# Cross-attention followed by an eight-expert routed feed-forward layer over 4096 tokens

A Trainium2 kernel in raw Bass, and a series of changes to it. Each change is traced through the code, then its result is given.

The kernel first runs attention over 32 token tiles as a software pipeline: at step `t` each engine works on tiles `t`, `t - 5`, `t - 6` and so on, and the sync engine moves projections, rows and expert matrices by DMA. Tokens are then grouped by expert into 36 slots, three of them mixed, and each slot gathers rows, turns them, multiplies by the two expert matrices and scatters the result. Slots 0 to 7 of the feed-forward pipeline are interleaved with the last attention steps, 34 to 41, and the rest run in a loop that starts at `NEXT` = 8. Every engine executes its own program in order, and named semaphores with running counts order the engines against each other, so a wait is met only if its producer's program can reach the increment.

## The inputs

The reference program's inputs, by name, type and shape:

~~~text
x: float32 [32, 128, 256]
ctx_1024: float32 [32, 128, 256]
L0_xattn_Wq: float32 [256, 256]
L0_xattn_bq: float32 [256]
L0_xattn_Wk: float32 [256, 256]
L0_xattn_bk: float32 [256]
L0_xattn_Wv: float32 [256, 256]
L0_xattn_bv: float32 [256]
L0_xattn_Wd: float32 [256, 256]
L0_xattn_bd: float32 [256]
L0_ffn_w_red: float32 [256, 16]
L0_ffn_wg: float32 [8, 16]
L0_ffn_W1: float32 [8, 256, 512]
L0_ffn_b1: float32 [8, 512]
L0_ffn_W2: float32 [8, 512, 256]
L0_ffn_b2: float32 [8, 256]
~~~

## The kernel

This version passes the check below. Parts that the changes do not touch are left out, as marked.

~~~python
import concourse.bass as bass
from concourse import mybir
from contextlib import ExitStack
P = 128
C = 256
NH = 16
HD = C // NH
NT = 32
NTOK = NT * P
NE = 8
HID = 512
NG = 16
KC = C // P
KH = HID // P
MIX = 3
NS = NT + NE - 1 - MIX
NSP = NS + 1
NL = NE + 1
EXT = C + NL
NB_ = EXT
RS = EXT + 1
ROW = EXT + 2
RX = ROW
EPS = 1e-5
W1W = KC * HID + KH
NB = P // NH
NC_ = NB // 2
NG_ = NH
W3 = 3 * HD
XR = 14
XC = 4
CR = 5
RB = 6
YR = 4
LAGSB = 4
NH2 = NT // 2
R1 = 20
NH1 = R1 // 2
S1 = (R1 * P - NE * (P - 1)) // P + 1
S2 = NS - S1
S2P = S2 + 1
WHOLE = S2 - MIX
UNITS = WHOLE + 2 * MIX
HALF = P // 2
MIX_AT = NS - 3 - MIX
FAR = 64.0 * P
ROUND = 1.5 * 2.0 ** 23 * P
LAST = NT + 9
FIRST = NT + 2
HOLD = NT - CR
ROUTE = R1 + 7
SLOTS_AT = {t: (t - FIRST,) for t in range(FIRST, LAST + 1)}
NEXT = LAST + 1 - FIRST
MATRIX_AT = (21, 23, 25, 27, 27, 29, 29, 31, 31, 32, 32, 33, 33, 33, 34, 34)
B2_IN = 35
B2_PARTS = 2
STEADY = FIRST + 2
FILLS = {7: 10, 32: 5, 33: 5, 35: 6}
FILLS_ROWS = 8
SECOND_AT = NEXT + 6
INVERSE_IN = (NEXT + 3, NEXT + 4)
ROWS_FIRST = 2
DOUBLE = 3
TAKEN_BY_SCALAR = (6, 7, 8, 9, 10, 11)
SCORES_AT = NEXT + 1
LATE_UP = {NEXT - 1: (1,), NEXT: (3,), NEXT + 1: (5,), NEXT + 2: (7,), NEXT + 3: (9,), NEXT + 4: (11,)}
LATE_TURNED = {NEXT - 1: (2,), NEXT: (4,), NEXT + 1: (6,), NEXT + 2: (8,), NEXT + 3: (10,), NEXT + 5: (13,)}
BLOCKS_STEADY, BLOCKS_ROUTING, BLOCKS_DRAIN = 3, 4, 2
TURNED_FIRST = (7, *range(NT, STEADY))
OUTPUT_FIRST = range(NT, STEADY)
PAD_FIRST = range(ROUTE + 1, NT)
SELR = NH2 + 2
SCANNED = 3
RV_COUNTS = SCANNED + 2
PIECES = (("gsub", R1), ("rv_a", RV_COUNTS), ("rv_a", RV_COUNTS + 5), ("rv_a", RV_COUNTS + 8), ("rv_a", RV_COUNTS + 12),
          ("selk_a", 1), ("selk_a", 2))
SEMS = ("ld_xx ld_cc ld_x0 ld_x1 ld_x2 ld_c0 ld_c1 st_q0 st_q1 ld_q0 ld_q1 st_r0 st_r1 st_r2 st_r3 st_r4 ld_wq ld_wkv ld_wd ld_wo ld_g ld_gr ld_gt ld_b ld_bd "
        "ld_bc ld_w1 ld_w2 ld_b2 filled ident iotas const cp mask4 pad0 nmax gpow ctr0 ctr gmm gate gx gxs "
        "wqs wTq gsq nr2 wide qq kv kvad qad xb kx pad qk mx lsub exp sm rsm norm tr_a axv axs pvo oT wd x2 nb gm gsub "
        "scaled score st0 va0 va1 ve rs oh cnt rv selr selp selk invmm texp idg ids yo yb "
        "oh_a cnt_a cnt_r rv_a selr_a selp_a selk_a invmm_a texp_a idg_a taken_a "
        "gat0 gat1 gat2 gat3 gat4 gat5 xg sca0 sca1 sca2 sca3 w1s w1a gT gsum rsc up hid htr second gtr gel down").split()
def live(t):
    return 0 <= t < NT
def slotted(s):
    return 0 <= s < NS
def mixed(s):
    return MIX_AT <= s < MIX_AT + MIX
def column(s):
    return s if s < MIX_AT else s + NS - MIX_AT - MIX if mixed(s) else s - MIX
def units(s):
    return [S1 + WHOLE + 2 * (s - MIX_AT) + h for h in range(2)] if mixed(s) else [column(s)]
def build(nc, x, xc, wkvT, wqT, wdT, Wd, bkvq, bd, bd_col, w_redT, wgT_in, wg, W1b, W2, b2, out):
    f32, bf16, i32 = mybir.dt.float32, mybir.dt.bfloat16, mybir.dt.int32
    ALU, ACT, AX = mybir.AluOpType, mybir.ActivationFunctionType, mybir.AxisListType.X
    qkv_scr = nc.dram_tensor("qkv_scr", [NT // 2, P, NH, 2, W3], f32, kind="Internal").ap()
    row_scr = nc.dram_tensor("row_scr", [NTOK, ROW], f32, kind="Internal").ap()
    es = ExitStack()
    with es:
        def sb(name, shape, dt=f32):
            return es.enter_context(nc.sbuf_tensor(name, shape, dt))
        S = {n: es.enter_context(nc.semaphore(n)) for n in SEMS}
        w1b = sb("w1b", [P, NE, W1W])
        b2b = sb("b2b", [P, NE * C])
        w1f = w1b[:, :, :].rearrange("p e n -> p (e n)")
        w2 = sb("w2", [P, NE * KH * C])
        wA = sb("wA", [P, KC * (3 * C + NL)])
# ... lines 108 to 154 left out
        def bank(name):
            return es.enter_context(nc.psum_tensor(name, [P, 512], f32))
# ... lines 157 to 159 left out
        def fl(t):
            return t[:, :, :].rearrange("p a b -> p (a b)")
# ... lines 162 to 181 left out
        def early(o, *shape):
            t = r0[:, o:o + (shape[0] if len(shape) == 1 else shape[0] * shape[1])]
            return t if len(shape) == 1 else t.rearrange("p (a b) -> p a b", b=shape[1])
        def late(o, *shape):
            t = x1[:, o:o + (shape[0] if len(shape) == 1 else shape[0] * shape[1])]
            return t if len(shape) == 1 else t.rearrange("p (a b) -> p a b", b=shape[1])
# ... lines 188 to 198 left out
        selr = [x0[:, 1152 * k:1152 * (k + 1)].bitcast(bf16).rearrange("p (r n) -> p r n", n=SELR)[:, :, 0:NH2]
                for k in range(2)]
        selk = [x0[:, 2304 + 720 * k:3024 + 720 * k].bitcast(bf16)[:, 0:3 * S2P * NH2]
                .rearrange("p (w k n) -> p w k n", w=3, k=S2P) for k in range(2)]
        key, top, inc = late(0, NT - R1, NE), late(96, NT - R1), late(128, NE, NT)
# ... lines 204 to 213 left out
        yo = [r0[:, RB * ROW + k * C:RB * ROW + (k + 1) * C] for k in range(YR)]
        w1s = [r1[:, k * W1W:(k + 1) * W1W] for k in range(2)]
        hT = [wA[:, k * HID:(k + 1) * HID].rearrange("p (k c) -> p k c", k=KH) for k in range(2)]
        gT = [wA[:, 2 * HID + k * C:2 * HID + (k + 1) * C].rearrange("p (a c) -> p a c", a=KC) for k in range(2)]
        xg = [r0[:, RB * ROW + (YR + 1 + k) * C:RB * ROW + (YR + 2 + k) * C] for k in range(2)]
        yb = [r0[:, RB * ROW + YR * C:RB * ROW + (YR + 1) * C], r1[:, 2 * W1W:2 * W1W + C]]
        gsum = [sb(f"gsum{k}", [P, 1])[:, :] for k in range(2)]
        rsc = [sb(f"rsc{k}", [P, 1])[:, :] for k in range(2)]
        bH = [bKV, bL]
        second1 = [x0[:, W1W * j:W1W * (j + 1)] for j in range(MIX)]
        first_bias = [x0[:, W1W * MIX + KH * j:W1W * MIX + KH * (j + 1)] for j in range(MIX)]
        second2 = [fl(xt)[:, KH * C * j:KH * C * (j + 1)] for j in range(MIX)]
        def spread(in_):
            return in_.unsqueeze(2).broadcast_to((P, NG_, NC_, HD))
        def quarter(t):
            return t.rearrange("p (g c i) -> p g c i", g=NG_, c=NC_)
        mask_k = mask4[:, :].unsqueeze(1).unsqueeze(3).broadcast_to((P, NG_, NC_, HD))
        def sync_setup(eng):
            eng.dma_start(wT[:, :, 2 * C:3 * C], wqT).then_inc(S["ld_wq"], 16)
            eng.dma_start(wT[:, :, 0:2 * C], wkvT).then_inc(S["ld_wkv"], 16)
            eng.dma_start(bqkv[:, :, :].rearrange("p k c -> p (k c)"), bkvq.broadcast_to((P, 3 * C))
                          ).then_inc(S["ld_b"], 16)
        def sync_setup_output(eng):
            eng.dma_start(wst, Wd.rearrange("(a p) c -> p a c", p=P)).then_inc(S["ld_wo"], 16)
            eng.dma_start(wD[:, :, 0:C], wdT).then_inc(S["ld_wd"], 16)
            eng.dma_start(bdb[:, 0:C], bd.rearrange("(o n) -> o n", o=1).broadcast_to((P, C))).then_inc(S["ld_bd"], 16)
            eng.dma_start(bdm, bd_col).then_inc(S["ld_bc"], 16)
        def expert(eng, m):
            n = m % NE
            if m < NE:
                eng.dma_start(w1b[:, n, :], W1b[n]).then_inc(S["ld_w1"], 16)
            else:
                eng.dma_start(w2[:, n * KH * C:(n + 1) * KH * C], W2[n]).then_inc(S["ld_w2"], 16)
        def sync_x(eng, n):
            if n < NT:
                if n >= XR:
                    eng.wait_ge(S["x2"], n - XR + 2)
                eng.dma_start(xt[:, n % XR:n % XR + 2, 0:C], x[n // 2]).then_inc(S[f"ld_x{n // 2 % 3}"], 16)
        def sync_xc(eng, c):
            if c < NT:
                if c >= XC:
                    eng.wait_ge(S["qq"], c - XC + 2)
                eng.dma_start(xcT[:, c % XC:c % XC + 2, :, :], xc[c // 2]).then_inc(S[f"ld_c{c // 2 % 2}"], 16)
        def sync_inputs(eng):
            eng.wait_ge(S["ld_xx"], 16)
            sync_xc(eng, 2)
            sync_x(eng, 2)
            eng.wait_ge(S["ld_x0"], 16)
            sync_setup_output(eng)
            sync_x(eng, 4)
        def sync_row(eng, g):
            if live(g):
                eng.wait_ge(S["nb"], g + 1)
                eng.wait_ge(S["score"], g + 1)
                eng.dma_start(row_scr[g * P:(g + 1) * P, :], cat[g % CR][:, 0:ROW]).then_inc(S[f"st_r{g % CR}"], 16)
        def sync_matrices(eng, t):
            for m in range(2 * NE):
                if MATRIX_AT[m] == t:
                    expert(eng, m)
        def sync_attention(eng):
            sync_inputs(eng)
            for t in range(LAST + 2):
                p = t // 2
                if live(t) and t % 2 == 1:
                    eng.wait_ge(S["qad"], t + 1)
                    eng.dma_start(qkv_scr[p], qkv[p % 2][:, :, :, :]).then_inc(S[f"st_q{p % 2}"], 16)
                    sync_xc(eng, t + 3)
                    sync_x(eng, t + 5)
                    sync_matrices(eng, t)
                sync_row(eng, t - 10)
                if live(t) and t % 2 == 1:
                    eng.wait_ge(S[f"st_q{p % 2}"], (p // 2 + 1) * 16)
                    if p > 1:
                        eng.wait_ge(S["kx"], t - 3)
                        eng.wait_ge(S["pad"], t - 3)
                    for h in range(2):
                        eng.dma_start(ql[p % 2][64 * h:64 * (h + 1), :, :, :],
                                      qkv_scr[p].rearrange("(h c g) x w d -> h x c g (w d)", h=2, c=NC_)[h]
                                      ).then_inc(S[f"ld_q{p % 2}"], 16)
                if not live(t) or t % 2 == 0:
                    sync_matrices(eng, t)
                m = t - B2_IN
                if 0 <= m < B2_PARTS:
                    if m == 0:
                        eng.wait_ge(S["gxs"], 1)
                    h = NE * C // B2_PARTS
                    eng.dma_start(b2b[:, m * h:(m + 1) * h], b2.rearrange("e c -> (e c)").rearrange("(o n) -> o n", o=1)
                                  [:, m * h:(m + 1) * h].broadcast_to((P, h))).then_inc(S["ld_b2"], 16)
        def pool_setup(eng):
            eng.memset(ident[:, :], 0.0).then_inc(S["filled"], 1)
            eng.memset(mean, -1.0 / C)
            eng.memset(gate[:, :, NE:NL], -C ** -1.5)
            eng.memset(half[:, :], -0.5)
            eng.memset(half2[:, :], -0.5)
            eng.memset(half8[:, :], -0.5)
            eng.memset(va[:, :], 0.0)
            eng.memset(ve[:, :], 1.0).then_inc(S["filled"], 1)
            eng.wait_ge(S["filled"], 1)
            eng.affine_select(out=ident[:, :], in_=ident[:, :], compare_op=ALU.not_equal, fill=1.0,
                              base=0, pattern=[[-1, P]], channel_multiplier=1).then_inc(S["ident"], 1)
            eng.iota(io_r1[:, :], [[1, P]], base=0, channel_multiplier=0, allow_small_or_imprecise_dtypes=True)
            eng.iota(io_k1[:, :], [[P, NSP]], base=0, channel_multiplier=0,
                     allow_small_or_imprecise_dtypes=True).then_inc(S["iotas"], 1)
# ... lines 317 to 339 left out
        def pool_norm(eng):
            eng.wait_ge(S["filled"], 2)
            eng.wait_ge(S["nmax"], 1)
            eng.tensor_tensor(nri[:, :], nrm[:, :], half8[:, :], ALU.pow).then_inc(S["gpow"], 1)
# ... lines 344 to 355 left out
        def pool_expand(eng, t, z):
# ... lines 357 to 366 left out
            eng.tensor_tensor(quarter(kx[:, z % 2, :]), spread(ql[z // 2 % 2][:, :, z % 2, 0:HD]), mask_k,
                              ALU.mult).then_inc(S["kx"], 1)
        def pool_attention(eng, bound):
            for t in range(-1, LAST + 1):
# ... lines 371 to 400 left out
                if live(w):
                    eng.wait_ge(S["gm"], w + 1)
                    eng.tensor_scalar(glog[:, w, :], cat[w % CR][:, C:C + NE], gm[:, :], None,
                                      ALU.add).then_inc(S["gsub"], 1)
# ... lines 405 to 407 left out
        def pool_drain(eng, t, z, bound):
            if t == FIRST + 2:
                pool_ffn(eng, t - FIRST, bound)
                eng.wait_ge(S["w1s"], 1)
                pool_expand(eng, t, z)
            else:
                pool_expand(eng, t, z)
                pool_ffn(eng, t - FIRST, bound)
# ... lines 416 to 447 left out
        def pool_end(eng):
            for k in range(YR):
                eng.wait_ge(S[f"sca{k}"], len(range(k, NS, YR)) * 16)
        def vector_setup(eng):
            eng.memset(pad[:, :, :], 0.0).then_inc(S["pad0"], 1)
            eng.wait_ge(S["iotas"], 1)
            for wide, row, n in ((io_r, io_r1, P), (io_k, io_k1, NSP)):
# ... lines 455 to 478 left out
        def shared(s1):
            return s1 + 7 < STEADY
        def blocks(s1):
            if not shared(s1):
                return 0
            t = s1 + 7
            return (BLOCKS_DRAIN if t >= FIRST else BLOCKS_STEADY if t >= NT else
                    BLOCKS_ROUTING if t >= ROUTE or t == 7 else BLOCKS_STEADY)
        def by_vector(s1):
            return sum(1 for s in range(s1 + 1) if blocks(s) < NC_)
        def by_scalar(s1):
            return sum(1 for s in range(s1 + 1) if blocks(s) > 0)
        def expand(eng, s1):
            b = blocks(s1)
            if b < NC_:
                eng.wait_ge(S["tr_a"], s1 + 1)
                if 0 < b and s1 + 7 in TURNED_FIRST:
                    eng.wait_ge(S["axs"], by_scalar(s1))
                if s1 > 0:
                    eng.wait_ge(S["pvo"], s1)
                else:
                    eng.wait_ge(S["mask4"], 1)
                eng.tensor_tensor(quarter(ax[:, :])[:, :, b:, :],
                                  bA[:, 0:C].rearrange("p (g i) -> p g i", g=NG_).unsqueeze(2)
                                  .broadcast_to((P, NG_, NC_ - b, HD)),
                                  mask4[:, b:].unsqueeze(1).unsqueeze(3).broadcast_to((P, NG_, NC_ - b, HD)),
                                  ALU.mult).then_inc(S["axv"], 1)
# ... lines 506 to 532 left out
        def vector_kv(eng, a):
            eng.wait_ge(S["kv"], a + 1)
            if a == 0:
                eng.wait_ge(S["ld_b"], 16)
            if a > 3:
                eng.wait_ge(S[f"st_q{a // 2 % 2}"], a // 4 * 16)
            eng.tensor_tensor(record(a)[:, 0:3:2, :, :], bKV[:, :].rearrange("p (w x c) -> p w x c", w=2, c=HD),
                              bqkv[:, 0:2, :].rearrange("p w (x c) -> p w x c", c=HD), ALU.add).then_inc(S["kvad"], 1)
        def vector_q(eng, a):
            eng.wait_ge(S["qq"], a + 1)
            eng.wait_ge(S["rs"], a + 1)
            eng.scalar_tensor_tensor(record(a)[:, 1, :, :], bQ[:, 0:C].rearrange("p (x c) -> p x c", c=HD),
                                     cat[(a - 10) % CR][:, RX:RX + 1],
                                     bqkv[:, 2, :].rearrange("p (x c) -> p x c", c=HD), ALU.mult, ALU.add)
            if a >= XR:
                eng.wait_ge(S["x2"], a - XR + 1)
            eng.tensor_copy(xt[:, a % XR, C:EXT], bQ[:, C:EXT]).then_inc(S["qad"], 1)
        def vector_attention(eng):
            for t in range(LAST + 1):
# ... lines 552 to 578 left out
                if live(w):
# ... lines 580 to 588 left out
                    eng.tensor_reduce(gm[:, :], cat[w % CR][:, C:C + NE], AX, ALU.max,
                                      negate=True).then_inc(S["gm"], 1)
                if live(s0) and ROUTE < t < STEADY:
                    normed(eng, s0)
                if t == ROUTE + 1:
                    vector_early(eng, 0)
                if live(a) and t >= 7:
                    vector_kv(eng, a)
                    if live(a + 2):
                        vector_stats(eng, a + 2)
                if ROUTE + 1 < t < ROUTE + 7:
                    vector_early(eng, t - ROUTE)
                if live(a) and t >= 7:
                    vector_q(eng, a)
                if t == ROUTE + 1:
                    vector_early(eng, 1)
                if live(s0) and t >= STEADY:
                    normed(eng, s0)
                if t == NT + 8:
                    vector_late(eng, 0)
                for s in SLOTS_AT.get(t, ()):
                    if t > NT + 8:
                        vector_slot(eng, s)
                        continue
                    if s == 1:
                        vector_early(eng, 8)
                    vector_weights(eng, s)
                    if live(s1 + 1) and t + 1 >= STEADY:
                        expand(eng, s1 + 1)
                    if s == 1:
                        vector_early(eng, 9)
                    vector_turned(eng, s)
                    vector_down(eng, s)
        def record(a):
            return qkv[a // 2 % 2][:, :, a % 2, :].rearrange("p x (w c) -> p w x c", c=HD)
        def vector_early(eng, part):
            def after(i_):
                rv_a[0] += 1
                i_.then_inc(S["rv_a"], 1)
                eng.wait_ge(S["rv_a"], rv_a[0])
# ... lines 629 to 661 left out
            if part == 8:
                after(eng.tensor_tensor(tcmp_a, pinc.unsqueeze(1).broadcast_to((P, S1, NE)),
                                        io_k[:, 0:S1, 0:1].broadcast_to((P, S1, NE)), ALU.is_le))
                after(eng.tensor_reduce(tsum_a, tcmp_a, AX, ALU.add))
                eng.tensor_scalar(texp[:, 0:S1], tsum_a, float(NE - 1), None, ALU.min).then_inc(S["texp_a"], 1)
            if part in (5, 6):
                k = part - 5
# ... lines 669 to 686 left out
        def vector_late(eng, part):
            def after(i_):
                rv[0] += 1
                i_.then_inc(S["rv"], 1)
                eng.wait_ge(S["rv"], rv[0])
# ... lines 692 to 749 left out
            if part == 12:
                eng.wait_ge(S["invmm"], 1)
                after(eng.tensor_scalar(inv2, bO[:, 0:S2], -float(P), None, ALU.add))
                after(eng.scalar_tensor_tensor(inv, bO[:, S2P:S2P + S2], float(P), inv2, ALU.mult, ALU.add))
                eng.tensor_scalar(idg[:, S1:NS], inv, 0.0, None, ALU.max).then_inc(S["idg"], 1)
                after(eng.tensor_scalar(emp, bO[:, S2P:S2P + S2], 0.0, float(NTOK + P), ALU.is_equal, ALU.mult))
                eng.tensor_tensor(ids[:, S1:NS], emp, inv, ALU.add).then_inc(S["ids"], 1)
            if part == 13:
                eng.scalar_tensor_tensor(unit, tinc, float(P), delta, ALU.mult, ALU.add)
# ... lines 759 to 766 left out
                after(eng.tensor_reduce(tsum, tcmp, AX, ALU.add))
                eng.tensor_scalar(texp[:, S1:S1 + UNITS], tsum, float(NE - 1), None, ALU.min).then_inc(S["texp"], 1)
        def vector_slot(eng, s):
            vector_weights(eng, s)
# ... lines 771 to 779 left out
        def vector_weights(eng, s):
            n = s - 1
            if n == 0:
                eng.wait_ge(S["texp_a"], 1)
                eng.wait_ge(S["ld_w1"], 16 * NE)
            if n == S1:
                eng.wait_ge(S["texp"], 1)
            if slotted(n):
                held_v[n] = [eng.value_load(texp[0:1, u:u + 1], min_val=0, max_val=NE - 1) for u in units(n)]
                if mixed(n) or n in TAKEN_BY_SCALAR:
                    return
                ex = held_v[n][0]
                if n > 1:
                    eng.wait_ge(S["gel"], n - 1)
                eng.tensor_scalar(w1s[n % 2], w1f[:, bass.ds(ex * W1W, W1W)], 1.0, None,
                                  ALU.mult).then_inc(S["w1s"], 1)
        def vector_turned(eng, s):
            n = s - 1
            if slotted(n):
                eng.wait_ge(S["gtr"], n + 1)
                if n > 1:
                    eng.wait_ge(S["up"], n - 1)
                eng.tensor_copy(gT[n % 2][:, :, :], bT[:, 0:C].rearrange("p (a c) -> p a c", a=KC)).then_inc(S["gT"], 1)
        def vector_hidden(eng, s):
            a = s - 2
            if mixed(a):
                eng.wait_ge(S["up"], a + 1)
                eng.wait_ge(S["gel"], a - 1)
                eng.tensor_copy(w1s[a % 2][:, 0:HID], bH[a % 2][:, :]).then_inc(S["hid"], 1)
        def down_bank(b):
            return bX if b == NS - 1 else bQ
        def vector_down(eng, s):
            b = s - 3
            if b == 0:
                eng.wait_ge(S["ld_b2"], 16 * B2_PARTS)
            if slotted(b):
                k = b % YR
                eng.tensor_reduce(gsum[b % 2], gr[b % RB][:, C:C + NE], AX, ALU.add).then_inc(S["gsum"], 1)
                eng.wait_ge(S["gsum"], b + 1)
                eng.reciprocal(rsc[b % 2], gsum[b % 2]).then_inc(S["rsc"], 1)
                eng.wait_ge(S["rsc"], b + 1)
                for h, eb in enumerate(held_v[b]):
                    n = slice(HALF * h, HALF * (h + 1)) if mixed(b) else slice(0, P)
                    i_ = eng.scalar_tensor_tensor(yb[b % 2][n, :], b2b[n, bass.ds(eb * C, C)], rsc[b % 2][n, :],
                                                  gr[b % RB][n, 0:C], ALU.mult, ALU.add)
                i_.then_inc(S["yb"], 1)
                eng.wait_ge(S["yb"], b + 1)
                if b >= YR:
                    eng.wait_ge(S[f"sca{k}"], b // YR * 16)
                eng.wait_ge(S["down"], b + 1)
                eng.scalar_tensor_tensor(yo[k], down_bank(b)[:, 0:C], rsc[b % 2], yb[b % 2],
                                         ALU.mult, ALU.add).then_inc(S["yo"], 1)
        def moments(eng, w):
            eng.wait_ge(S["rs"], w + 10)
            eng.activation(junk[:, :], cat[w % CR][:, 0:C], ACT.Square, bias=cat[w % CR][:, EXT - 1:EXT],
                           scale=C ** -0.5, accum_out=va[:, 1:2]).then_inc(S["va1"], 1)
        def scalar_attention(eng):
# ... lines 837 to 847 left out
            for t in range(LAST + 1):
                a, z, s0, s1, w, d = t, t - 5, t - 6, t - 7, t - 8, t - 9
                if live(z) and t in PAD_FIRST:
                    scalar_pad(eng, z)
                if live(s1) and t in TURNED_FIRST:
                    scalar_expand(eng, s1)
                if live(s0):
# ... lines 855 to 857 left out
                    eng.activation(pr.rearrange("p (m e j c) -> p m c e j", m=KC, e=2, j=NH),
                                   bL[:, 0:C].rearrange("p (m c e j) -> p m c e j", m=KC, c=NC_, e=2),
                                   ACT.Exp, scale=HD ** -0.5).then_inc(S["exp"], 1)
                if live(s1) and shared(s1) and t not in TURNED_FIRST:
                    scalar_expand(eng, s1)
                if live(z) and t not in PAD_FIRST:
                    scalar_pad(eng, z)
                if t == FIRST + 3:
                    for s in SLOTS_AT[FIRST + 2]:
                        scalar_ffn(eng, s)
                for s in SLOTS_AT.get(t, ()):
                    if s >= ROWS_FIRST:
                        scalar_rows(eng, s)
                        scalar_weights(eng, s)
                if live(s1) and t in OUTPUT_FIRST:
                    scalar_output(eng, s1)
                if live(w):
                    eng.wait_ge(S["gm"], w + 1)
                    moments(eng, w)
                if live(d):
                    scalar_row(eng, t, d)
                if live(s1) and t not in OUTPUT_FIRST:
                    scalar_output(eng, s1)
                for s in SLOTS_AT.get(t, ()):
                    if s < ROWS_FIRST:
                        scalar_rows(eng, s)
                    if t != FIRST + 2:
                        scalar_ffn(eng, s)
        def scalar_scores(eng):
            eng.wait_ge(S["scaled"], CR)
            for d in range(HOLD, NT):
                eng.activation(cat[d % CR][:, C:C + NE], gsc[:, d - HOLD, :], ACT.Exp).then_inc(S["score"], 1)
                eng.wait_ge(S["score"], d + 1)
        def scalar_output(eng, s1):
            eng.wait_ge(S["pvo"], s1 + 1)
            if s1 > 0:
                eng.wait_ge(S["wd"], s1)
            eng.activation(oT[:, :, :].rearrange("p m (i b) -> p m i b", i=NH),
                           bO[:, 0:C].rearrange("p (m b i) -> p m i b", m=KC, i=NH),
                           ACT.Copy).then_inc(S["oT"], 1)
        def scalar_pad(eng, z):
            eng.wait_ge(S[f"ld_q{z // 2 % 2}"], (z // 4 + 1) * 32)
# ... lines 900 to 903 left out
            for h in range(2):
                n = slice(64 * h, 64 * (h + 1))
                i_ = eng.activation(pad[n, z % 3, :].rearrange("p (k g h d) -> p k g h d", k=2, g=NG_, h=2)
                                    [:, :, :, h, :], ql[z // 2 % 2][n, :, z % 2, HD:W3]
                                    .rearrange("p g (k d) -> p k g d", k=2), ACT.Copy)
            i_.then_inc(S["pad"], 1)
        def scalar_row(eng, t, d):
            eng.wait_ge(S["rs"], t + 2)
            r = cat[d % CR][:, RS:RS + 1]
            eng.wait_ge(S["gsub"], d + 1)
            if d < HOLD:
                eng.activation(cat[d % CR][:, C:C + NE], glog[:, d, :], ACT.Exp, scale=r).then_inc(S["score"], 1)
            else:
                eng.activation(gsc[:, d - HOLD, :], glog[:, d, :], ACT.Copy, scale=r).then_inc(S["scaled"], 1)
        def scalar_expand(eng, s1):
            eng.wait_ge(S["tr_a"], s1 + 1)
# ... lines 920 to 929 left out
        def scalar_rows(eng, s):
            n = s - 1
            if slotted(n):
                k = n % RB
                eng.wait_ge(S[f"gat{k}"], (n // RB + 1) * 16)
                if n > 1:
                    eng.wait_ge(S["gtr"], n - 1)
                eng.activation(xg[n % 2], gr[k][:, 0:C], ACT.Identity, bias=gr[k][:, NB_:NB_ + 1],
                               scale=gr[k][:, RS:RS + 1]).then_inc(S["xg"], 1)
        def scalar_second(eng, s):
            j, half = (s - SECOND_AT) // 2, (s - SECOND_AT) % 2
            if 0 <= j < MIX:
                u = units(MIX_AT + j)
                if j == 0 and half == 0:
                    eng.wait_ge(S["texp"], 1)
                    eng.wait_ge(S["idg"], 1)
                    eng.wait_ge(S["x2"], NT)
                if half == 0:
                    e0 = eng.value_load(texp[0:1, u[0]:u[0] + 1], min_val=0, max_val=NE - 1)
                    eng.activation(first_bias[j], w1f[:, bass.ds(e0 * W1W + KC * HID, KH)], ACT.Copy)
                e1 = eng.value_load(texp[0:1, u[1]:u[1] + 1], min_val=0, max_val=NE - 1)
                if half == 0:
                    eng.activation(second1[j], w1f[:, bass.ds(e1 * W1W, W1W)], ACT.Copy)
                else:
                    eng.activation(second2[j], w2[:, bass.ds(e1 * (KH * C), KH * C)], ACT.Copy).then_inc(S["second"], 1)
        def scalar_weights(eng, s):
            n = s - 1
            if n in TAKEN_BY_SCALAR:
                ex = eng.value_load(texp[0:1, n:n + 1], min_val=0, max_val=NE - 1)
                eng.wait_ge(S["gel"], n - 1)
                eng.activation(w1s[n % 2], w1f[:, bass.ds(ex * W1W, W1W)], ACT.Copy).then_inc(S["w1a"], 1)
        def scalar_ffn(eng, s):
            a = s - 2
            if slotted(a):
                eng.wait_ge(S["up"], a + 1)
                if a > 1:
                    eng.wait_ge(S["down"], a - 1)
                if mixed(a):
                    j = a - MIX_AT
                    eng.wait_ge(S["htr"], j + 1)
                    for k in range(KH):
                        for h, b1 in enumerate((first_bias[j], second1[j][:, KC * HID:W1W])):
                            n = slice(HALF * h, HALF * (h + 1))
                            i_ = eng.activation(hT[a % 2][:, k, n], bA[:, k * P + HALF * h:k * P + HALF * (h + 1)],
                                                ACT.Gelu, bias=b1[:, k:k + 1])
                    i_.then_inc(S["gel"], 1)
                    return
                for k in range(KH):
                    i_ = eng.activation(hT[a % 2][:, k, :], bH[a % 2][:, k * P:(k + 1) * P], ACT.Gelu,
                                        bias=w1s[a % 2][:, KC * HID + k:KC * HID + k + 1])
                i_.then_inc(S["gel"], 1)
        def fill(eng, n, bank_=bX):
            for _ in range(n):
                eng.transpose(bank_[:, 0:P], ident[:, :], ident[:, :])
        def tensor_setup(eng):
            eng.wait_ge(S["ident"], 1)
            fill(eng, 16)
            tensor_means(eng)
            fill(eng, 4, bA)
        def tensor_means(eng):
            eng.wait_ge(S["ld_wq"], 16)
            for k in range(KC):
                i_ = eng.matmul(bX[:, 0:C], mean, wT[:, k, 2 * C:3 * C], start=(k == 0), stop=(k == KC - 1))
            i_.then_inc(S["wqs"], 1)
        def tensor_weights(eng):
            eng.wait_ge(S["ctr"], 1)
            eng.wait_ge(S["ld_gt"], 16)
            for k in range(KC):
                i_ = eng.matmul(bY[:, C + k * NE:C + (k + 1) * NE], wrc[0:NG, k, :], wgT[:, :], start=True, stop=True)
            i_.then_inc(S["gmm"], 1)
# ... lines 1000 to 1013 left out
        def logits(eng, out_, stat, moving):
            for q in range(2):
                for m in range(KC):
                    for r in range(4):
                        g = 8 * q + 4 * m + r
                        i_ = eng.matmul(out_[32 * r:32 * (r + 1), m * P:(m + 1) * P]
                                        .rearrange("p (c q j) -> p c q j", c=NC_, q=2)[:, :, q, :],
                                        stat[:, 32 * g:32 * (g + 1)], moving[:, g * 64:(g + 1) * 64],
                                        start=True, stop=True)
            return i_
        def values(eng, out_, stat, moving):
            for q in range(2):
                for m in range(KC):
                    for r in range(4):
                        g = 8 * q + 4 * m + r
                        i_ = eng.matmul(out_[32 * r:32 * (r + 1), m * P + q * 64:m * P + (q + 1) * 64],
                                        stat[:, 32 * g:32 * (g + 1)],
                                        moving[:, (8 * m + 2 * r + q) * 64:(8 * m + 2 * r + q + 1) * 64],
                                        start=True, stop=True)
            return i_
        def tensor_attention(eng):
            for t in range(LAST + 1):
# ... lines 1036 to 1038 left out
                if live(s0):
                    eng.wait_ge(S["kx"], s0 + 1)
                    eng.wait_ge(S["pad"], s0 + 1)
                    if s0 > 0:
                        eng.wait_ge(S["exp"], s0)
                    logits(eng, bL, pad[:, s0 % 3, 0:2 * C], kx[:, s0 % 2, :]).then_inc(S["qk"], 1)
                if t == ROUTE + 2:
                    eng.wait_ge(S["cnt_r"], 1)
# ... lines 1047 to 1074 left out
                if live(s1):
                    if s1 > 0:
                        eng.wait_ge(S["oT"], s1)
                    values(eng, bO, pad[:, s1 % 3, 2 * C:4 * C], ax[:, :]).then_inc(S["pvo"], 1)
                slots = SLOTS_AT.get(t, ())
                for s in slots:
# ... lines 1081 to 1107 left out
        def tensor_turn(eng, t, s1):
            eng.wait_ge(S["norm"], s1 + 1)
            if s1 > 0:
                eng.wait_ge(S["axv"], by_vector(s1 - 1))
                eng.wait_ge(S["axs"], by_scalar(s1 - 1))
            for k in range(KC):
                i_ = eng.transpose(bA[:, k * P:(k + 1) * P], a2[s1 % 2][:, k * P:(k + 1) * P], ident[:, :])
            i_.then_inc(S["tr_a"], 1)
# ... lines 1116 to 1125 left out
        def tensor_counts_a(eng):
            eng.wait_ge(S["oh_a"], 1)
            eng.wait_ge(S["const"], 1)
            eng.matmul(bA[:, C:C + NE * R1], tri[:, :], ohe_a, start=True, stop=True)
            eng.matmul(bY[:, EXT:EXT + NE * R1], ones[:, :], ohe_a, start=True, stop=True).then_inc(S["cnt_a"], 1)
# ... lines 1131 to 1140 left out
        def tensor_counts(eng):
            eng.wait_ge(S["oh"], 1)
            eng.wait_ge(S["x2"], NT)
            eng.wait_ge(S["axv"], by_vector(NT - 1))
            eng.wait_ge(S["axs"], by_scalar(NT - 1))
            eng.matmul(bY[:, 0:NT * NE], tri[:, :], ohe, start=True, stop=True)
            eng.matmul(bA[:, 0:NT * NE], ones[:, :], ohe, start=True, stop=True).then_inc(S["cnt"], 1)
# ... lines 1148 to 1160 left out
        def tensor_up(eng, s):
            a = s - 2
            if slotted(a):
# ... lines 1164 to 1167 left out
                if a > 1:
                    eng.wait_ge(S["gel"], a - 1)
                eng.wait_ge(S["gT"], a + 1)
                if mixed(a):
                    j = a - MIX_AT
                    u = units(a)
                    eng.wait_ge(S["second"], j + 1)
                    e0 = held_t[a] = eng.value_load(texp[0:1, u[0]:u[0] + 1], min_val=0, max_val=NE - 1)
                    for c in range(KC):
                        eng.matmul(bH[a % 2][0:HALF, :], gT[a % 2][:, c, 0:HALF],
                                   w1f[:, bass.ds(e0 * W1W + c * HID, HID)], start=(c == 0), stop=(c == KC - 1))
                        i_ = eng.matmul(bH[a % 2][HALF:P, :], gT[a % 2][:, c, HALF:P],
                                        second1[j][:, c * HID:(c + 1) * HID], start=(c == 0), stop=(c == KC - 1))
                    i_.then_inc(S["up"], 1)
                    return
                if a in TAKEN_BY_SCALAR:
                    eng.wait_ge(S["w1a"], sum(1 for n in TAKEN_BY_SCALAR if n <= a))
                else:
                    eng.wait_ge(S["w1s"], sum(1 for n in range(a + 1) if not mixed(n) and n not in TAKEN_BY_SCALAR))
                for k in range(KH):
                    for c in range(KC):
                        i_ = eng.matmul(bH[a % 2][:, k * P:(k + 1) * P],
                                        w1s[a % 2][:, c * HID + k * P:c * HID + (k + 1) * P],
                                        gT[a % 2][:, c, :], start=(c == 0), stop=(c == KC - 1))
                i_.then_inc(S["up"], 1)
        def tensor_rows(eng, s):
            n = s - 1
            if slotted(n):
                eng.wait_ge(S["xg"], n + 1)
                if n > 0:
                    eng.wait_ge(S["gT"], n)
                for k in range(KC):
                    i_ = eng.transpose(bT[:, k * P:(k + 1) * P], xg[n % 2][:, k * P:(k + 1) * P], ident[:, :])
                i_.then_inc(S["gtr"], 1)
        def tensor_hidden(eng, s):
            a = s - 2
            if mixed(a):
                eng.wait_ge(S["hid"], a - MIX_AT + 1)
                eng.wait_ge(S["gel"], a)
                for k in range(KH):
                    i_ = eng.transpose(bA[:, k * P:(k + 1) * P], w1s[a % 2][:, k * P:(k + 1) * P], ident[:, :])
                i_.then_inc(S["htr"], 1)
        def tensor_down(eng, s):
            b = s - 3
            if b == 0:
                eng.wait_ge(S["texp_a"], 1)
                eng.wait_ge(S["ld_w2"], 16 * NE)
            if b == S1:
                eng.wait_ge(S["texp"], 1)
            if slotted(b):
                if mixed(b):
# ... lines 1219 to 1223 left out
                elif b < NS - 1:
                    eng.wait_ge(S["yo"], b)
                eng.wait_ge(S["gel"], b + 1)
                if mixed(b):
                    for k in range(KH):
                        eng.matmul(bQ[0:HALF, 0:C], hT[b % 2][:, k, 0:HALF],
                                   w2[:, bass.ds(eb * (KH * C) + k * C, C)], start=(k == 0), stop=(k == KH - 1))
                        i_ = eng.matmul(bQ[HALF:P, 0:C], hT[b % 2][:, k, HALF:P],
                                        second2[b - MIX_AT][:, k * C:(k + 1) * C], start=(k == 0), stop=(k == KH - 1))
                    i_.then_inc(S["down"], 1)
                    return
                for k in range(KH):
                    i_ = eng.matmul(down_bank(b)[:, 0:C], hT[b % 2][:, k, :],
                                    w2[:, bass.ds(eb * (KH * C) + k * C, C)],
                                    start=(k == 0), stop=(k == KH - 1))
                i_.then_inc(S["down"], 1)
        rv_a, rv, held_v, held_t = [0], [0], {}, {}
        engines = es.enter_context(nc.Block(no_gpsimd_drain=True))
        @engines.sync
        def _(eng):
            sync_setup(eng)
            sync_attention(eng)
        @engines.gpsimd
        def _(eng):
            pool_setup(eng)
            bound = eng.to_reg(NTOK - 1)
            pool_attention(eng, bound)
            for s in range(NEXT, NS + LAGSB):
                pool_ffn(eng, s, bound)
            pool_end(eng)
        @engines.vector
        def _(eng):
            vector_setup(eng)
            vector_attention(eng)
            for s in range(NEXT, NS + LAGSB):
                vector_slot(eng, s)
        @engines.scalar
        def _(eng):
            scalar_attention(eng)
            for s in range(NEXT, NS + LAGSB):
                if s != SCORES_AT + 1 and not mixed(s - 3):
                    scalar_rows(eng, s)
                scalar_weights(eng, s)
                if mixed(s - 2):
                    scalar_rows(eng, s + 1)
                scalar_ffn(eng, s)
                scalar_second(eng, s)
                if s == SCORES_AT:
                    scalar_rows(eng, s + 1)
                    scalar_scores(eng)
        @engines.tensor
        def _(eng):
            tensor_setup(eng)
            tensor_attention(eng)
            for s in range(NEXT, NS + LAGSB):
                tensor_up(eng, s)
                tensor_rows(eng, s)
                lo = (s - INVERSE_IN[0]) * NH2
                if s in INVERSE_IN:
                    tensor_inverse(eng, lo, lo + NH2 // 2)
                tensor_down(eng, s)
                if s in INVERSE_IN:
                    tensor_inverse(eng, lo + NH2 // 2, lo + NH2)
                tensor_hidden(eng, s)
def laid_out(inputs, np):
    def blocks(w, n):
        return w.reshape(n, P, -1).transpose(1, 0, 2)
    i = {k.replace("L0_xattn_", "").replace("L0_ffn_", ""): np.asarray(v) for k, v in inputs.items()}
    x, ctx = i["x"], i["ctx_1024"]
    def by_channel(w):
        return w.reshape(-1, NH, HD).transpose(0, 2, 1).reshape(-1, C)
# ... lines 1295 to 1314 left out
def kernel(**inputs):
# ... lines 1316 to 1320 left out
    for name, laid in laid_out(inputs, np).items():
        a = np.ascontiguousarray(laid)
        arrays[f"in_{name}"] = a
        args.append(nc.dram_tensor(f"in_{name}", a.shape, mybir.dt.from_np(a.dtype), kind="ExternalInput").ap())
    out = nc.dram_tensor("out", [NTOK, C], mybir.dt.float32, kind="ExternalOutput").ap()
# ... lines 1326 to 1329 left out
~~~

## The check

Each version is built for the chip and then run in the instruction-level simulator with its race detector on. The run must end, and the outputs must be finite and agree with the reference within bounds. A version can fail by a data race (a PSUM bank conflict among them), a semaphore race, a deadlock, NaN or inf, wrong values, a read of memory that it has not written, or a refusal by the build. The simulator fills memory that was never written with NaN and refuses most reads of bytes that still belong to an earlier tile.

## Change 1, to the kernel above

This one passes the check and is taken as given; some later changes start from it.

~~~diff
--- before.py
+++ after.py
@@ -51,7 +51,7 @@
 ROUTE = R1 + 7
 SLOTS_AT = {t: (t - FIRST,) for t in range(FIRST, LAST + 1)}
 NEXT = LAST + 1 - FIRST
-MATRIX_AT = (21, 23, 25, 27, 27, 29, 29, 31, 31, 32, 32, 33, 33, 33, 34, 34)
+MATRIX_AT = (13, 15, 17, 19, 21, 23, 25, 25, 27, 27, 29, 29, 31, 31, 32, 32)
 B2_IN = 35
 B2_PARTS = 2
 STEADY = FIRST + 2
@@ -60,6 +60,8 @@
 SECOND_AT = NEXT + 6
 INVERSE_IN = (NEXT + 3, NEXT + 4)
 ROWS_FIRST = 2
+TAKEN_AT = 2
+MOMENTS_HELD = FIRST
 DOUBLE = 3
 TAKEN_BY_SCALAR = (6, 7, 8, 9, 10, 11)
 SCORES_AT = NEXT + 1
@@ -613,10 +615,10 @@
                     if s == 1:
                         vector_early(eng, 8)
                     vector_weights(eng, s)
+                    if s == TAKEN_AT:
+                        vector_early(eng, 9)
                     if live(s1 + 1) and t + 1 >= STEADY:
                         expand(eng, s1 + 1)
-                    if s == 1:
-                        vector_early(eng, 9)
                     vector_turned(eng, s)
                     vector_down(eng, s)
         def record(a):
@@ -869,20 +871,26 @@
                     if s >= ROWS_FIRST:
                         scalar_rows(eng, s)
                         scalar_weights(eng, s)
+                if t == MOMENTS_HELD + 1:
+                    scalar_gate(eng, t - 1)
                 if live(s1) and t in OUTPUT_FIRST:
                     scalar_output(eng, s1)
-                if live(w):
-                    eng.wait_ge(S["gm"], w + 1)
-                    moments(eng, w)
-                if live(d):
-                    scalar_row(eng, t, d)
+                if t == MOMENTS_HELD + 1:
+                    scalar_rows(eng, 1)
+                if t != MOMENTS_HELD:
+                    scalar_gate(eng, t)
                 if live(s1) and t not in OUTPUT_FIRST:
                     scalar_output(eng, s1)
                 for s in SLOTS_AT.get(t, ()):
-                    if s < ROWS_FIRST:
-                        scalar_rows(eng, s)
                     if t != FIRST + 2:
                         scalar_ffn(eng, s)
+        def scalar_gate(eng, t):
+            w, d = t - 8, t - 9
+            if live(w):
+                eng.wait_ge(S["gm"], w + 1)
+                moments(eng, w)
+            if live(d):
+                scalar_row(eng, t, d)
         def scalar_scores(eng):
             eng.wait_ge(S["scaled"], CR)
             for d in range(HOLD, NT):
~~~

## Change 2, on top of change 1

~~~diff
--- before.py
+++ after.py
@@ -51,7 +51,7 @@
 ROUTE = R1 + 7
 SLOTS_AT = {t: (t - FIRST,) for t in range(FIRST, LAST + 1)}
 NEXT = LAST + 1 - FIRST
-MATRIX_AT = (13, 15, 17, 19, 21, 23, 25, 25, 27, 27, 29, 29, 31, 31, 32, 32)
+MATRIX_AT = (21, 23, 25, 27, 27, 29, 29, 31, 31, 32, 32, 33, 33, 33, 34, 34)
 B2_IN = 35
 B2_PARTS = 2
 STEADY = FIRST + 2
~~~

The change puts the sixteen `MATRIX_AT` steps back to 21 through 34 and keeps the held `scalar_gate` and the later `vector_early(eng, 9)`. Two things are to be checked: whether the sync engine's `score` waits ahead of the last `expert` loads can be met while `scalar_gate` is held, and whether `ld_w1` and `ld_w2` each reach `16 * NE` without depending on an engine that waits for them.

At steps 32 to 34 `sync_matrices` follows `sync_row(eng, t - 10)`, so the last two loads stand behind the row of tile 24, where `eng.wait_ge(S["score"], g + 1)` asks for 25. `scalar_row` adds to `score` for tile `t - 9`, so the 25th increment belongs to scalar step 33. The held work is step 34's, the 26th increment, and the sync engine first asks for 26 at step 35, past the last `expert` load. No `score` wait ahead of an `expert` load needs held work.

Entries 0 to 7 load `w1b` at steps 21 to 31, and entries 8 to 15 load `w2` at 31 to 34: eight increments of 16 each, 128 = `16 * NE`. The vector engine asks for `ld_w1` at slot 1, step 35; `tensor_down` asks for `ld_w2` at slot 3, step 37. Scalar step 33 asks for `gm` 26, of vector step 33, and then for `gsub` 25, which follows `gm` 25 of vector step 32. Both load waits lie further on in their programs. The loads also come later than in the version it starts from, behind every wait that ordered them there.

Verdict: it passes the check.

Result: the version passed the check.

## Change 3, on top of change 2

~~~diff
--- before.py
+++ after.py
@@ -63,7 +63,8 @@
 TAKEN_AT = 2
 MOMENTS_HELD = FIRST
 DOUBLE = 3
-TAKEN_BY_SCALAR = (6, 7, 8, 9, 10, 11)
+FETCHED = 6
+WR = 4
 SCORES_AT = NEXT + 1
 LATE_UP = {NEXT - 1: (1,), NEXT: (3,), NEXT + 1: (5,), NEXT + 2: (7,), NEXT + 3: (9,), NEXT + 4: (11,)}
 LATE_TURNED = {NEXT - 1: (2,), NEXT: (4,), NEXT + 1: (6,), NEXT + 2: (8,), NEXT + 3: (10,), NEXT + 5: (13,)}
@@ -81,7 +82,7 @@
         "wqs wTq gsq nr2 wide qq kv kvad qad xb kx pad qk mx lsub exp sm rsm norm tr_a axv axs pvo oT wd x2 nb gm gsub "
         "scaled score st0 va0 va1 ve rs oh cnt rv selr selp selk invmm texp idg ids yo yb "
         "oh_a cnt_a cnt_r rv_a selr_a selp_a selk_a invmm_a texp_a idg_a taken_a "
-        "gat0 gat1 gat2 gat3 gat4 gat5 xg sca0 sca1 sca2 sca3 w1s w1a gT gsum rsc up hid htr second gtr gel down").split()
+        "gat0 gat1 gat2 gat3 gat4 gat5 xg sca0 sca1 sca2 sca3 w1s w1d0 w1d1 w1d2 w1d3 gT gsum rsc up hid htr second gtr gel down").split()
 def live(t):
     return 0 <= t < NT
 def slotted(s):
@@ -90,6 +91,8 @@
     return MIX_AT <= s < MIX_AT + MIX
 def column(s):
     return s if s < MIX_AT else s + NS - MIX_AT - MIX if mixed(s) else s - MIX
+def fetched(s):
+    return FETCHED <= s < NS and not mixed(s)
 def units(s):
     return [S1 + WHOLE + 2 * (s - MIX_AT) + h for h in range(2)] if mixed(s) else [column(s)]
 def build(nc, x, xc, wkvT, wqT, wdT, Wd, bkvq, bd, bd_col, w_redT, wgT_in, wg, W1b, W2, b2, out):
@@ -222,6 +225,9 @@
         gsum = [sb(f"gsum{k}", [P, 1])[:, :] for k in range(2)]
         rsc = [sb(f"rsc{k}", [P, 1])[:, :] for k in range(2)]
         bH = [bKV, bL]
+        w1d = [b[:, :, :, :].rearrange("p x t w -> p (x t w)")[:, 0:W1W] for b in (*qkv, *ql)]
+        def first_matrix(a):
+            return w1d[a % WR] if fetched(a) else w1s[a % 2]
         second1 = [x0[:, W1W * j:W1W * (j + 1)] for j in range(MIX)]
         first_bias = [x0[:, W1W * MIX + KH * j:W1W * MIX + KH * (j + 1)] for j in range(MIX)]
         second2 = [fl(xt)[:, KH * C * j:KH * C * (j + 1)] for j in range(MIX)]
@@ -301,6 +307,21 @@
                     h = NE * C // B2_PARTS
                     eng.dma_start(b2b[:, m * h:(m + 1) * h], b2.rearrange("e c -> (e c)").rearrange("(o n) -> o n", o=1)
                                   [:, m * h:(m + 1) * h].broadcast_to((P, h))).then_inc(S["ld_b2"], 16)
+        def sync_first(eng, n):
+            if n == FETCHED:
+                eng.wait_ge(S["texp_a"], 1)
+                eng.wait_ge(S["kx"], NT)
+                eng.wait_ge(S["pad"], NT)
+                for k in range(2):
+                    eng.wait_ge(S[f"st_q{k}"], NH2 // 2 * 16)
+            if n == S1:
+                eng.wait_ge(S["texp"], 1)
+            if fetched(n):
+                if n - WR >= FETCHED:
+                    eng.wait_ge(S["gel"], n - WR + 1)
+                ex = eng.value_load(texp[0:1, column(n):column(n) + 1], min_val=0, max_val=NE - 1)
+                eng.dma_start(w1d[n % WR], W1b.rearrange("e p n -> (e p) n")[bass.ds(ex * P, P), :]
+                              ).then_inc(S[f"w1d{n % WR}"], 16)
         def pool_setup(eng):
             eng.memset(ident[:, :], 0.0).then_inc(S["filled"], 1)
             eng.memset(mean, -1.0 / C)
@@ -788,7 +809,7 @@
                 eng.wait_ge(S["texp"], 1)
             if slotted(n):
                 held_v[n] = [eng.value_load(texp[0:1, u:u + 1], min_val=0, max_val=NE - 1) for u in units(n)]
-                if mixed(n) or n in TAKEN_BY_SCALAR:
+                if mixed(n) or fetched(n):
                     return
                 ex = held_v[n][0]
                 if n > 1:
@@ -870,7 +891,6 @@
                 for s in SLOTS_AT.get(t, ()):
                     if s >= ROWS_FIRST:
                         scalar_rows(eng, s)
-                        scalar_weights(eng, s)
                 if t == MOMENTS_HELD + 1:
                     scalar_gate(eng, t - 1)
                 if live(s1) and t in OUTPUT_FIRST:
@@ -960,12 +980,6 @@
                     eng.activation(second1[j], w1f[:, bass.ds(e1 * W1W, W1W)], ACT.Copy)
                 else:
                     eng.activation(second2[j], w2[:, bass.ds(e1 * (KH * C), KH * C)], ACT.Copy).then_inc(S["second"], 1)
-        def scalar_weights(eng, s):
-            n = s - 1
-            if n in TAKEN_BY_SCALAR:
-                ex = eng.value_load(texp[0:1, n:n + 1], min_val=0, max_val=NE - 1)
-                eng.wait_ge(S["gel"], n - 1)
-                eng.activation(w1s[n % 2], w1f[:, bass.ds(ex * W1W, W1W)], ACT.Copy).then_inc(S["w1a"], 1)
         def scalar_ffn(eng, s):
             a = s - 2
             if slotted(a):
@@ -984,7 +998,7 @@
                     return
                 for k in range(KH):
                     i_ = eng.activation(hT[a % 2][:, k, :], bH[a % 2][:, k * P:(k + 1) * P], ACT.Gelu,
-                                        bias=w1s[a % 2][:, KC * HID + k:KC * HID + k + 1])
+                                        bias=first_matrix(a)[:, KC * HID + k:KC * HID + k + 1])
                 i_.then_inc(S["gel"], 1)
         def fill(eng, n, bank_=bX):
             for _ in range(n):
@@ -1188,14 +1202,14 @@
                                         second1[j][:, c * HID:(c + 1) * HID], start=(c == 0), stop=(c == KC - 1))
                     i_.then_inc(S["up"], 1)
                     return
-                if a in TAKEN_BY_SCALAR:
-                    eng.wait_ge(S["w1a"], sum(1 for n in TAKEN_BY_SCALAR if n <= a))
+                if fetched(a):
+                    eng.wait_ge(S[f"w1d{a % WR}"], 16 * sum(1 for n in range(a % WR, a + 1, WR) if fetched(n)))
                 else:
-                    eng.wait_ge(S["w1s"], sum(1 for n in range(a + 1) if not mixed(n) and n not in TAKEN_BY_SCALAR))
+                    eng.wait_ge(S["w1s"], a + 1)
                 for k in range(KH):
                     for c in range(KC):
                         i_ = eng.matmul(bH[a % 2][:, k * P:(k + 1) * P],
-                                        w1s[a % 2][:, c * HID + k * P:c * HID + (k + 1) * P],
+                                        first_matrix(a)[:, c * HID + k * P:c * HID + (k + 1) * P],
                                         gT[a % 2][:, c, :], start=(c == 0), stop=(c == KC - 1))
                 i_.then_inc(S["up"], 1)
         def tensor_rows(eng, s):
@@ -1251,6 +1265,8 @@
         def _(eng):
             sync_setup(eng)
             sync_attention(eng)
+            for n in range(FETCHED, NS):
+                sync_first(eng, n)
         @engines.gpsimd
         def _(eng):
             pool_setup(eng)
@@ -1271,7 +1287,6 @@
             for s in range(NEXT, NS + LAGSB):
                 if s != SCORES_AT + 1 and not mixed(s - 3):
                     scalar_rows(eng, s)
-                scalar_weights(eng, s)
                 if mixed(s - 2):
                     scalar_rows(eng, s + 1)
                 scalar_ffn(eng, s)
~~~

The change has the sync engine fetch the first matrices of unmixed slots from `FETCHED` on by DMA into `w1d`, laid over `qkv` and `ql`, in place of scalar and vector copies into `w1s`. Two things are to be checked: whether all uses of `qkv` and `ql` end before `sync_first` overwrites them, and whether `sync_attention`'s `score` waits can be met before `tensor_up` needs `w1d2`.

`w1d` takes `W1W` = 1028 columns of each of the two `qkv` and two `ql` buffers. Before the first fetch `sync_first` waits for `kx` 32 and `pad` 32; `pool_expand` and `scalar_pad`, which read `ql`, add one per tile, and there are 32 tiles. It also waits for `NH2 // 2 * 16` = 128 on `st_q0` and `st_q1`, eight stores of `qkv` at 16 each. These uses end before the overwrite.

The fetch loop stands after `sync_attention(eng)`. There `sync_row` at step 37 takes tile 27 and waits for `score` 28. `scalar_row` adds to `score` only for `d < HOLD`, 27 times; the 28th increment is in `scalar_scores`, at `SCORES_AT` = 9 of the scalar engine's last loop.

Iteration 8 comes first: `scalar_ffn` has `a` = 6 and waits for `up` 7. `tensor_up` gives that increment for `a` = 6, and `fetched(6)` makes it wait for `w1d2` 16. Only `sync_first` adds to `w1d2`, first for `n` = 6, behind the `score` wait. Scalar waits for tensor, tensor for sync, sync for scalar.

Verdict: it deadlocks.

Result: the version deadlocked.

~~~text
DeadlockException: Deadlock detected!
simulate(): machine quiescent with 37 timeline(s) still parked — deadlock:
  Core 0: ACT waits for PE, PE waits for SP, SP waits for ACT.
  Core 0: ACT is stuck at I-4755 (EventSemaphore, just before kernel.py:1000): up (Sem222) is 6 and must be >= 7. PE I-7448 (Matmult, kernel.py:1211) would add 1, but comes 7 instructions after I-7441, where PE is stuck; 29 more instructions would add to it.
  Core 0: PE is stuck at I-7441 (Matmult, kernel.py:1211): w1d2 (Sem217) is 0 and must be >= 16. SP I-357 (DMACopy, kernel.py:323) would add 16, but comes 15 instructions after I-324
~~~

## Change 4, on top of change 1

~~~diff
--- before.py
+++ after.py
@@ -871,14 +871,13 @@
                     if s >= ROWS_FIRST:
                         scalar_rows(eng, s)
                         scalar_weights(eng, s)
-                if t == MOMENTS_HELD + 1:
-                    scalar_gate(eng, t - 1)
                 if live(s1) and t in OUTPUT_FIRST:
                     scalar_output(eng, s1)
-                if t == MOMENTS_HELD + 1:
-                    scalar_rows(eng, 1)
-                if t != MOMENTS_HELD:
-                    scalar_gate(eng, t)
+                if live(w):
+                    eng.wait_ge(S["gm"], w + 1)
+                    moments(eng, w)
+                if live(d):
+                    scalar_row(eng, t, d)
                 if live(s1) and t not in OUTPUT_FIRST:
                     scalar_output(eng, s1)
                 for s in SLOTS_AT.get(t, ()):
~~~

The change writes the moments and row work back inline at every step of `scalar_attention`, removing the calls to `scalar_gate` and the `scalar_rows(eng, 1)` call between them. Two things are to be checked: whether `xg[0]` is written and `xg` counted for row 0 before `tensor_rows` transposes it, and whether `moments` and `scalar_row` each run once per tile, in the order the `rs` and `gm` waits assume.

`scalar_rows(eng, s)` fills `xg` for row `s - 1`, so row 0 belongs to slot 1, which `SLOTS_AT` puts at step 35. The call left in the step loop is under `if s >= ROWS_FIRST:`, with `ROWS_FIRST = 2`, and the later loop starts at 8. Slot 1 has no call, so `tensor_rows` at slot 1 waits for `xg` 1 with the count at 0.

The next increment is row 1's, in scalar step 36, behind that step's `Exp` of tile 30. This `Exp` waits for `lsub` 31, which the vector engine adds in its step 36. The vector engine stands in step 35: `vector_turned` waits for `gtr` 1, which the same transposes add. None can move. By count alone, rows 1 to 35 give 35 increments, and the last row asks for 36.

`moments` takes tiles 0 to 31 at steps 8 to 39, `scalar_row` at 9 to 40, once each and in order; `w + 10` and `t + 2` name the same `rs` count. That place holds, but the run cannot end.

Verdict: it deadlocks.

Result: the version deadlocked.

~~~text
DeadlockException: Deadlock detected!
simulate(): machine quiescent with 17 timeline(s) still parked — deadlock:
  Core 0: PE waits for ACT, ACT waits for DVE, DVE waits for PE.
  Core 0: PE is stuck at I-6848 (Matmult, kernel.py:1207): xg (Sem209) is 0 and must be >= 1. ACT I-4367 (Activation, k
~~~
